# Macaron block: top-2 expert feed-forward, Mamba layer, expert feed-forward again

A Trainium2 kernel in raw Bass, and a series of changes to it. Each change is traced through the code, then its result is given.

The kernel runs 2048 tokens of width 128 through a routed expert layer (two of eight experts per token), a Mamba layer, and a second routed expert layer. Each expert layer walks 39 tiles of 128 routed rows with a ring of six: Pool gathers rows from DRAM, PE transposes and multiplies, ACT copies the gate weights and applies Gelu, DVE copies the up weights and forms the product, and Pool scatters the results. The Mamba layer works in four groups of 512 tokens and 16 states, with PE spreading rows into PSUM banks, ACT forming decays, DVE scanning and Pool multiplying. SP issues the plain loads and stores. Engines are ordered only by hand-counted semaphores: DMAs add 16, compute instructions normally add 1, and PSUM banks are reused by name under those counts.

## The inputs

The reference program's inputs, by name, type and shape:

~~~text
L0_attn_x: float32 [8, 256, 128]
L0_attn_W_in: float32 [256, 128]
L0_attn_W_conv: float32 [128, 1, 4]
L0_attn_b_conv: float32 [128]
L0_attn_W_xproj: float32 [32, 128]
L0_attn_W_dt: float32 [128, 128]
L0_attn_b_dt: float32 [128]
L0_attn_A_log: float32 [128, 16]
L0_attn_ln_gamma: float32 [128]
L0_attn_ln_beta: float32 [128]
L0_attn_W_out: float32 [128, 128]
L0_attn_b_out: float32 [128]
L0_ffn_gate_w: float32 [8, 128]
L0_ffn_gate_up_w: float32 [8, 1024, 128]
L0_ffn_down_w: float32 [8, 128, 512]
~~~

## The kernel

This version passes the check below. Parts that the changes do not touch are left out, as marked.

~~~python
from contextlib import ExitStack
import concourse.bass as bass
from concourse import mybir
ALU = mybir.AluOpType
ACT = mybir.ActivationFunctionType
AX = mybir.AxisListType
F32 = mybir.dt.float32
F32R = mybir.dt.float32r
BF16 = mybir.dt.bfloat16
I32 = mybir.dt.int32
I16 = mybir.dt.int16
U32 = mybir.dt.uint32
P = 128
B, L, D = 8, 256, 128
T = B * L
C = T // P
GROUPS, GC = 4, C // 4
GT = GC * P
E, F, TOPK = 8, 512, 2
FC = F // P
J = TOPK * C
NT = (T * TOPK - E) // P + E
RING = 6
UNROLL = 6
HEAD, TAIL = 6, 3
LOOPS = (NT - TAIL - HEAD) // UNROLL
TURN_AHEAD, DOWN_AFTER = 2, 2
X_SLOTS, W_SLOTS, H_SLOTS = 3, 3, 3
assert TURN_AHEAD == 2 and TURN_AHEAD < TAIL and DOWN_AFTER <= HEAD
PUT_AFTER = RING + TURN_AHEAD + DOWN_AFTER
PER_SLOT = tuple(len(range(r, NT, RING)) for r in range(RING))
HALVES = slice(0, F // 2), slice(F // 2, F)
GU = 2 * F
WCOLS = GU + FC * D
N = 16
TAPS = 4
PAD = TAPS
BLEN = L + PAD
EPS = 1e-5
BC_PARTS = 3
BCR = BC_PARTS * 2 * N
IN_BANK, Z_BANK, DECAY_BANK = 2, 4, 4
DT_BANK, BC_BANK = 6, 7
Y_AFTER = 2
PE_BC_AT, ACT_HI_AT, DVE_LO_AT, PE_DT_AT = 2, 5, 6, 5
ACT_ABS_AT, ACT_RELU_AT, ACT_EXP_AT, ACT_LN_AT = 7, 8, 10, 11
POOL_DELTA_AT, POOL_GATE_AT = 11, 12
Y_BANK = (0, 1, 7, 6)
TURN_BANK = 0
LOGITS_BANK = 2
CENTRED_BANK = 6
FAR = -3e38
START_BANK = 7
POOL_ADDS = 2
X_BANK, GATE_BANK, UP_BANK, RESULT_BANK = (0, 7), (1, 3), (2, 6), (4, 5)
SETUP_BANK = 3, 1, 7
SPARE_BANK = 1
B_LAG, C_LAG = 5, 4
JQ = 2
K_IDENT, K_CENTRE, K_GATE = 0, P, 2 * P
K_FIRST = K_GATE + E
K_TRI = K_FIRST + 8
K_IOTA = K_TRI + P // 2
K_TILES = K_IOTA + P * JQ // 2
K_BLOCK = K_TILES + NT * JQ // 2
K_TILE = K_BLOCK + J // 2
K_P = K_TILE + NT
K_SEL = K_P + 1
K_ORDER = K_SEL + 2 * N
K_COLS = K_ORDER + E
V_BCONV, V_BDT, V_GAMMA, V_BETA, V_CONV = 0, 1, 2, 3, 4
V_ALOG = V_CONV + TAPS
V_COLS = V_ALOG + N
M_INX, M_INZ, M_DT, M_OUT, M_BOUT, M_BC = 0, D, 2 * D, 3 * D, 4 * D, 5 * D
M_COLS = M_BC + BCR
assert GU == 2 * FC * D
assert HEAD + LOOPS * UNROLL == NT - TAIL and UNROLL % RING == 0 and UNROLL % 6 == 0
def past(value):
    return not isinstance(value, int) or value > 0
# ... lines 80 to 88 left out
def within(t):
    return not isinstance(t, int) or t < NT
def macaron_block(nc, x_in, experts_in, consts_in, vectors_in, mats_in, out):
    with ExitStack() as ctx:
        def sb(name, shape, dt=F32):
            return ctx.enter_context(nc.sbuf_tensor(name, shape, dt))
        def sem(name):
            return ctx.enter_context(nc.semaphore(name))
        xn_dram = [nc.dram_tensor(f"xn_rows_{l}", (T, D), F32).ap() for l in range(2)]
        y_dram = [nc.dram_tensor(f"expert_rows_{l}", (TOPK * T, D), F32).ap() for l in range(2)]
        ps = ctx.enter_context(nc.psum_tensor("ps", [P, 8, 512], F32))
        consts = sb("consts", [P, K_COLS])
        vectors = sb("vectors", [P, V_COLS])
        mats = sb("mats", [P, M_COLS])
        ident = consts[:, K_IDENT:K_IDENT + P]
        tri_b = consts[:, K_TRI:K_IOTA].bitcast(BF16)
        ones_b = sb("ones_b", [P, P], BF16)
        sel_r = sb("sel_r", [P, 2 * N], F32R)
        ones_f = sb("ones_f", [P, E])
        w_gate_up = sb("w_gate_up", [P, E, GU])
        w_now = sb("w_now", [P, W_SLOTS, GU])
        w_down = sb("w_down", [P, E, FC * D])
        ring_space = sb("ring_space", [P, 6 * GT])
        neg_half = sb("neg_half", [P, C])
        neg_one = sb("neg_one", [P, C])
        eps = sb("eps", [P, C])
        table_use = sb("table_use", [P, 4])
        conv_rows = sb("conv_rows", [P, TAPS, P])
        conv_w = sb("conv_w", [P, TAPS, P])
        flat_gate_up = w_gate_up[:].rearrange("p e w -> p (e w)")
        out_g = sb("out_g", [P, P])
        out_w = sb("out_w", [P, P])
        out_c = sb("out_c", [P, P])
        beta_b = sb("beta_b", [P, P])
        centred_gate = sb("centred_gate", [P, E])
        neg_a = sb("neg_a", [P, N])
        x = sb("x", [P, C, D])
        xn = sb("xn", [P, C, D])
        xnT = sb("xnT", [P, B, BLEN])
        stats = sb("stats", [P, C, 6])
        mv = sb("mv", [P, C, 2])
        var_e = sb("var_e", [P, C])
        rstd = sb("rstd", [P, C])
        yrstd = sb("yrstd", [P, C])
        var_y = sb("var_y", [P, C])
        shift = sb("shift", [P, C])
        neg_mean = sb("neg_mean", [P, C])
        shared = sb("shared", [P, 8 * GT])
        at_best = sb("at_best", [P, C, E])
# ... lines 138 to 156 left out
        JP = J // GROUPS
        PAIRS, PAIRS_G = J // JQ, JP // JQ
# ... lines 159 to 193 left out
        x_loaded = [sem(f"x_loaded_{g}") for g in range(GROUPS)]
        w_loaded, down_loaded = sem("w_loaded"), sem("down_loaded")
        dve_order, act_order, pool_order = sem("dve_order"), sem("act_order"), sem("pool_order")
        consts_ready = sem("consts_ready")
        setup_mm, setup_copied = sem("setup_mm"), sem("setup_copied")
        xnT_padded = sem("xnT_padded")
        var_ready, rstd_ready, shift_ready = sem("var_ready"), sem("rstd_ready"), sem("shift_ready")
        xn_ready = sem("xn_ready")
# ... lines 202 to 233 left out
        def spread(ap, axis, shape):
            return ap.unsqueeze(axis).to_broadcast(shape)
        def batch_pair(q):
            return xnT[:, 2 * q:2 * q + 2, PAD:BLEN]
        def y_bank(q):
            if isinstance(q, int):
                return ps[:, 7 - q % 2, :]
            return ps[:, bass.ds(q + 5, 1), :].rearrange("p o t -> p (o t)")
        def next_bank(q):
            if isinstance(q, int):
                return ps[:, 7 - (q + 1) % 2, :]
            return ps[:, bass.ds(q * -1 + 8, 1), :].rearrange("p o t -> p (o t)")
        def group_cols(q):
            return slice(q * GT, (q + 1) * GT) if isinstance(q, int) else bass.ds(q * GT, GT)
        def grp(g):
            return slice(g * GC, (g + 1) * GC)
        def wait_normalised(engine, s, g):
            engine.wait_ge(xn_ready, s * GROUPS + g + 1)
        def wait_output_added(engine, g):
            if g < POOL_ADDS:
                engine.wait_ge(out_added_pool, g + 1)
            else:
                engine.wait_ge(out_added, g - POOL_ADDS + 1)
        def add_output(engine, q, done):
            engine.wait_ge(out_scaled_s, q + 1)
            engine.tensor_tensor(x[:, grp(q), :].rearrange("p c d -> p (c d)"),
                                 x[:, grp(q), :].rearrange("p c d -> p (c d)"), out_scaled[:, q],
                                 ALU.add).then_inc(done, 1)
        block = ctx.enter_context(nc.Block())
        @block.sync
        def _(sp):
            sp.dma_start(consts[:, 0:K_FIRST], consts_in[:, 0:K_FIRST]).then_inc(consts_in_s, 16)
            for g in range(GROUPS):
                sp.dma_start(x[:, grp(g), :], x_in[:, grp(g), :]).then_inc(x_loaded[g], 16)
            sp.dma_start(consts[:, K_FIRST:K_COLS], consts_in[:, K_FIRST:K_COLS]).then_inc(consts_rest_s, 16)
            def load_down(experts):
                sp.dma_start(w_down[:, experts, :], experts_in[:, experts, GU:WCOLS]).then_inc(down_loaded, 16)
            for e in range(E):
                sp.dma_start(w_gate_up[:, e, :], experts_in[:, e, 0:GU]).then_inc(w_loaded, 16)
            for l in range(2):
                rows = xn_dram[l].rearrange("(p c) d -> p c d", p=P)
                y_rows = y_dram[l].rearrange("(p c k) d -> p c k d", k=TOPK, p=P)
                for g in range(GROUPS):
                    wait_normalised(sp, 2 * l, g)
                    sp.dma_start(rows[:, grp(g), :], xn[:, grp(g), :]).then_inc(xn_stored[g], 16)
                if l == 0:
                    load_down(slice(0, E // 2))
                    sp.wait_ge(gathered[0], 16)
                    load_down(slice(E // 2, E))
                    sp.dma_start(mats[:], mats_in).then_inc(mats_in_s, 16)
                    sp.dma_start(vectors[:], vectors_in).then_inc(vectors_in_s, 16)
                for r in range(RING):
                    sp.wait_ge(scattered[r], 16 * (l + 1) * PER_SLOT[r])
                for g in range(GROUPS):
                    sp.dma_start(ybuf[g], y_rows[:, grp(g)]).then_inc(y_loaded[g], 16)
            for g in range(GROUPS):
                sp.wait_ge(x_moved, GROUPS + g + 1)
                sp.dma_start(out[:, grp(g), :], x[:, grp(g), :]).then_inc(stored, 16)
            sp.wait_ge(stored, 16 * GROUPS)
        @block.gpsimd
        def _(pool):
            order = [0]
            def chain(ins):
                order[0] += 1
                ins.then_inc(pool_order, 1)
                pool.wait_ge(pool_order, order[0])
            pool.memset(ones_b[:], 1.0)
            pool.memset(ones_f[:], 1.0)
            pool.memset(picked[:, C, :], 0.0)
            pool.memset(neg_one[:], -1.0)
            pool.memset(eps[:], EPS)
            pool.memset(xnT[:, :, 0:PAD], 0.0).then_inc(xnT_padded, 1)
            chain(pool.memset(neg_half[:], -0.5))
            def rsqrt(s, g, groups=1):
                v = slice(g * GC, (g + groups) * GC)
                pool.wait_ge(var_ready, s * GROUPS + g + groups)
                pool.tensor_tensor(rstd[:, v], var_e[:, v], neg_half[:, v], ALU.pow).then_inc(rstd_ready, groups)
            def mean_shift(s, g, groups=1):
                v = slice(g * GC, (g + groups) * GC)
                pool.wait_ge(rstd_ready, s * GROUPS + g + groups)
                pool.tensor_tensor(shift[:, v], neg_mean[:, v], rstd[:, v], ALU.mult).then_inc(shift_ready, groups)
            def rsqrt_y(g):
                v = grp(g)
                pool.wait_ge(yvar_ready, g + 1)
                pool.tensor_tensor(yrstd[:, v], var_y[:, v], neg_half[:, v], ALU.pow).then_inc(yrstd_ready, 1)
            def ffn(l):
                t0 = l * NT
                def get(t):
                    r = t % RING
                    if t >= RING:
                        pool.wait_ge(x_turned, t0 + t - RING + 1)
                    pool.indirect_dma_start(
                        out=xg[:, r, :], out_offset=None, in_=xn_dram[l],
                        in_offset=bass.IndirectOffsetOnAxis(ap=get_i[:, t:t + 1].bitcast(U32), axis=0),
                        bounds_check=T - 1, oob_is_err=False).then_inc(gathered[r], 16)
                def put(t):
                    pool.wait_ge(y_ready, t0 + t + 1)
                    pool.indirect_dma_start(
                        out=y_dram[l], in_=ysb[:, t % RING, :], in_offset=None,
                        out_offset=bass.IndirectOffsetOnAxis(ap=put_i[:, t:t + 1].bitcast(U32), axis=0),
                        bounds_check=TOPK * T - 1, oob_is_err=False).then_inc(scattered[t % RING], 16)
# ... lines 335 to 344 left out
            def mamba():
# ... lines 346 to 350 left out
                pool.wait_ge(xn_ready, 2 * GROUPS)
                pool.tensor_tensor(x[:], x[:], spread(out_c[:], 1, [P, C, D]), ALU.add).then_inc(cb_added, 1)
                pool.wait_ge(cb_added, 1)
                def add_delta(q):
                    pool.tensor_tensor(delta[:, group_cols(q)], delta[:, group_cols(q)], soft, ALU.add
                                       ).then_inc(delta_ready, 1)
                def gate_delta(q):
                    pool.tensor_tensor(gate[:, group_cols(q)], gate[:, group_cols(q)], delta[:, group_cols(q)], ALU.mult
                                       ).then_inc(dg_ready, 1)
                def before(q, n):
                    if n == POOL_DELTA_AT:
                        pool.wait_ge(log_done, q + 2)
                    if n == POOL_GATE_AT:
                        pool.wait_ge(delta_ready, q + 2)
                def prepare(q, n):
                    if n == POOL_DELTA_AT:
                        add_delta(q + 1)
                    if n == POOL_GATE_AT:
                        gate_delta(q + 1)
                def step(k, n, ring_new):
# ... lines 371 to 374 left out
                    pool.tensor_tensor(hc[:, n % 4, :], hs[:, n % 4, :], c_row[:, n % 4, :],
                                       ALU.mult).then_inc(hc_ready, 1)
                for n in range(N):
                    before(0, n)
# ... lines 379 to 403 left out
        def _(act):
            def copy_turned(s, g):
                act.wait_ge(xn_turned, s * GROUPS + g + 1)
                nc.scalar.copy(batch_pair(g), ps[:, TURN_BANK + g % 2, :].rearrange("p (b t) -> p b t", b=2)
                               ).then_inc(xnT_ready, 1)
            order = [0]
            def normalise(s, g):
                act.wait_ge(shift_ready, (GROUPS if s else 0) + g + 1)
                if s:
                    act.wait_ge(xn_stored[g], 16)
                for c in range(g * GC, (g + 1) * GC):
                    i = nc.scalar.activation(xn[:, c, :], x[:, c, :], ACT.Identity, bias=shift[:, c:c + 1],
                                             scale=rstd[:, c:c + 1])
                i.then_inc(xn_ready, 1)
# ... lines 418 to 431 left out
            def load_table(function, i):
                nc.scalar.activation(table_use[:, i:i + 1], consts[:, 0:1], function)
            def row_ids(l):
                act.wait_ge(in_tile_ready, l + 1)
                nc.scalar.activation(ids_rhs[:, 1], in_tile[:], ACT.Copy, scale=consts[:, K_P:K_P + 1]).then_inc(rows_ready, 1)
            def second_weight(l):
                act.wait_ge(ldiff_ready, l + 1)
                nc.scalar.activation(e2[:], ldiff[:], ACT.Exp).then_inc(e2_ready, 1)
            def ffn(l):
                t0 = l * NT
                def x_copy(t, slot):
                    act.wait_ge(x_turned, t0 + t + 1)
                    if past(t0 + t - X_SLOTS + 1):
                        act.wait_ge(up_done, t0 + t - X_SLOTS + 1)
                    nc.scalar.copy(xT[:, slot % X_SLOTS, :], ps[:, X_BANK[slot % 2], 0:P]).then_inc(xT_ready, 1)
                def read_expert(t, slot):
                    act.reg_load(act_expert[slot % UNROLL], weights_i[0:1, bass.ds(t, 1)])
                def gate_weights(t, slot):
                    at = act.snap(act_expert[slot % UNROLL], min_val=0, max_val=E - 1) * GU
                    if past(t0 + t - W_SLOTS + 1):
                        act.wait_ge(gate_done, t0 + t - W_SLOTS + 1)
                    act.wait_ge(w_loaded, 16 * E)
                    nc.scalar.copy(w_now[:, slot % W_SLOTS, 0:F], flat_gate_up[:, bass.ds(at, F)]).then_inc(w_gate_ready, 1)
                def act_gelu(t, slot):
                    act.wait_ge(gate_done, t0 + t + 1)
                    if past(t0 + t - 1):
                        act.wait_ge(hact_done, 2 * (t0 + t - 1))
                    for half in HALVES:
                        nc.scalar.activation(gelu[:, slot % 2, half], ps[:, GATE_BANK[slot % 2], half], ACT.Gelu
                                             ).then_inc(gelu_done, 1)
                def step(i, slot, rounds):
                    if within(i + TURN_AHEAD + 1):
                        read_expert(i + TURN_AHEAD + 1, slot + TURN_AHEAD + 1)
                    act_gelu(i, slot)
                    if within(i + TURN_AHEAD):
                        gate_weights(i + TURN_AHEAD, slot + TURN_AHEAD)
                        x_copy(i + TURN_AHEAD, slot + TURN_AHEAD)
                act.wait_ge(experts_ready, l + 1)
                for t in range(TURN_AHEAD + 1):
                    read_expert(t, t)
                for t in range(TURN_AHEAD):
                    gate_weights(t, t)
                load_table(ACT.Gelu, 2 + l)
                for t in range(TURN_AHEAD):
                    x_copy(t, t)
                tile_steps(act, step)
            def mamba():
                def input_silu(q):
                    act.wait_ge(conv_done, q + 1)
                    if q >= 2:
                        act.wait_ge(gate_ready, q - 1)
                    nc.scalar.activation(silu[:, q % 2, :], ps[:, IN_BANK + q % 2, :], ACT.Silu,
                                         bias=vectors[:, V_BCONV:V_BCONV + 1]).then_inc(silu_done, 1)
                def bc_hi(q, bank):
                    nc.scalar.copy(bc[:, group_cols(q)], bank[0:BCR]).then_inc(bc_hi_done, 1)
                def dt_abs(q, bank):
                    nc.scalar.activation(soft, bank, ACT.Abs, bias=vectors[:, V_BDT:V_BDT + 1])
                def dt_positive(q, bank):
                    nc.scalar.activation(delta[:, group_cols(q)], bank, ACT.Relu, bias=vectors[:, V_BDT:V_BDT + 1]
                                         ).then_inc(dt_read, 1)
                def soft_exp(q):
                    nc.scalar.activation(soft, soft, ACT.Exp, scale=-1.0).then_inc(exp_done, 1)
                def soft_log(q):
                    nc.scalar.activation(soft, soft, ACT.Ln, bias=1.0).then_inc(log_done, 1)
# ... lines 496 to 545 left out
                def decay(q, n):
                    from_delta = delta[:, bass.ds(q * GT, GT)].rearrange("p (b t) -> p b t", b=2)[:, :, 1:L]
                    to = ps[:, DECAY_BANK + n % 2, :].rearrange("p (b t) -> p b t", b=2)[:, :, 1:L]
                    nc.scalar.activation(to, from_delta, ACT.Exp, scale=neg_a[:, n:n + 1]).then_inc(decay_ready, 1)
# ... lines 550 to 608 left out
        def _(pe):
            def keep_clock(n, bank=SPARE_BANK):
                for _ in range(n):
                    pe.matmul(ps[:, bank, :], ones_b[:], spread(ones_b[:], 1, [P, F // P, P]), start=True, stop=True)
            def turn_group(s, g):
                if s == 0:
                    pe.wait_ge(x_loaded[g], 16)
                elif s == 1:
                    wait_normalised(pe, s, g)
                else:
                    wait_output_added(pe, g)
                if g >= 2:
                    pe.wait_ge(xnT_ready, s * GROUPS + g - 1)
                rows = xn if s == 1 else x
                for c in range(GC):
                    t = pe.transpose(ps[:, TURN_BANK + g % 2, c * P:(c + 1) * P], rows[:, g * GC + c, :], ident)
                t.then_inc(xn_turned, 1)
            flat_down = w_down[:].rearrange("p e w -> p (e w)")
            def centre_gate():
                pe.matmul(ps[:, CENTRED_BANK, 0:E], consts[:, K_CENTRE:K_CENTRE + P], consts[:, K_GATE:K_GATE + E],
                          start=True, stop=True).then_inc(gate_centred, 1)
            def logits(l, g):
                pe.wait_ge(xnT_ready, 2 * l * GROUPS + g + 1)
                for c in range(GC):
                    at = 2 * g + c // 2, PAD + (c % 2) * P
                    m = pe.matmul(ps[:, LOGITS_BANK, (g * GC + c) * E:(g * GC + c + 1) * E],
                                  xnT[:, at[0], at[1]:at[1] + P], centred_gate[:], start=True, stop=True)
                m.then_inc(logits_ready, 1)
# ... lines 637 to 663 left out
                def turn_x(t, slot, n):
                    r = slot % RING
                    pe.wait_ge(gathered[r], (l * PER_SLOT[r] + n + 1) * 16)
                    if past(t0 + t - 1):
                        pe.wait_ge(xT_ready, t0 + t - 1)
                    pe.transpose(ps[:, X_BANK[slot % 2], 0:P], xg[:, r, :], ident).then_inc(x_turned, 1)
                def through_w(bank, slot, first):
                    for f in range(FC):
                        m = pe.matmul(ps[:, bank, f * P:(f + 1) * P],
                                      w_now[:, slot % W_SLOTS, first + f * P:first + (f + 1) * P],
                                      xT[:, slot % X_SLOTS, :], start=True, stop=True)
                    return m
# ... lines 676 to 681 left out
                def up(t, slot):
                    pe.wait_ge(w_up_ready, t0 + t + 1)
                    if past(t0 + t - 1):
                        pe.wait_ge(hact_done, 2 * (t0 + t - 1))
                    through_w(UP_BANK[slot % 2], slot, F).then_inc(up_done, 1)
# ... lines 687 to 696 left out
                def read_expert(t, slot):
                    pe.reg_load(weights_reg[slot % UNROLL], weights_i[0:1, bass.ds(t, 1)])
                def weights_at(slot, width):
                    return pe.snap(weights_reg[slot % UNROLL], min_val=0, max_val=E - 1) * width
# ... lines 701 to 723 left out
            def mamba():
# ... lines 725 to 733 left out
                def through_w_z(q):
                    if q >= 2:
                        pe.wait_ge(gate_ready, q - 1)
                    pe.matmul(ps[:, Z_BANK + q % 2, :], mats[:, M_INZ:M_INZ + D], batch_pair(q),
                              start=True, stop=True).then_inc(z_done, 1)
                def through_w_bc(q, bank):
                    pe.matmul(bank[0:BCR], mats[:, M_BC:M_BC + BCR], gate[:, group_cols(q)],
                              start=True, stop=True).then_inc(bc_made, 1)
                def through_w_dt(q, bank):
                    pe.matmul(bank, mats[:, M_DT:M_DT + D], gate[:, group_cols(q)],
                              start=True, stop=True).then_inc(dt_made, 1)
                setup()
                pe.wait_ge(x_moved, 1)
                pe.wait_ge(setup_copied, 3)
                keep_clock(12)
                turn_group(1, 0)
                convolve(0)
# ... lines 751 to 763 left out
                def spread_b(q, n, first=False):
                    if not first:
                        pe.wait_ge(bx_ready, q * N + n - 1)
                    pe.matmul(ps[:, n % 2, :], sel_r[0:BCR, n:n + 1].to_broadcast([BCR, P]),
                              bc[0:BCR, bass.ds(q * GT, GT)], start=True, stop=True).then_inc(b_spread, 1)
                def spread_c(q, n, first=False):
                    if not first:
                        pe.wait_ge(c_copied, q * N + n - 1)
                    pe.matmul(ps[:, 2 + n % 2, :], sel_r[0:BCR, N + n:N + n + 1].to_broadcast([BCR, P]),
                              bc[0:BCR, bass.ds(q * GT, GT)], start=True, stop=True).then_inc(c_spread, 1)
                def spread_ahead(q, n):
                    spread_b(q + (n + B_LAG) // N, (n + B_LAG) % N)
                    spread_c(q + (n + C_LAG) // N, (n + C_LAG) % N)
# ... lines 777 to 810 left out
                def y_rows(q):
                    pe.wait_ge(yT_ready, q + 1)
                    for c in range(GC):
                        m = pe.transpose(ps[:, Y_BANK[q], c * P:(c + 1) * P], y_chunk(q, c), ident)
                    m.then_inc(y_turned, 1)
                def through_w_out(q):
                    for c in range(GC):
                        m = pe.matmul(ps[:, 2 + q, c * P:(c + 1) * P], y_chunk(q, c), out_w[:], start=True, stop=True)
                    m.then_inc(out_done, 1)
                def y_chunk(q, c):
                    return xnT[:, 2 * q + c // 2, PAD + (c % 2) * P:PAD + (c % 2 + 1) * P]
# ... lines 822 to 827 left out
                        y_rows(2)
                    if n == N - 1:
                        pe.wait_ge(c_copied, GROUPS * N)
                        through_w_out(0)
                    sum_states(GROUPS - 1, n, False)
                    if n + B_LAG < N:
                        spread_b(GROUPS - 1, n + B_LAG)
                    if n + C_LAG < N:
                        spread_c(GROUPS - 1, n + C_LAG)
                through_w_out(1)
                pe.wait_ge(h_ready, GROUPS * N)
                through_w_out(2)
                y_rows(GROUPS - 1)
                through_w_out(3)
                pe.wait_ge(yvar_ready, 2)
                keep_clock(4, Y_BANK[1])
                turn_group(2, 0)
                logits(1, 0)
                turn_group(2, 1)
                turn_group(2, 2)
                logits(1, 1)
                turn_group(2, 3)
                logits(1, 2)
                logits(1, 3)
                keep_clock(12, START_BANK)
            weights_reg = [pe.alloc_register(f"weights_{r}") for r in range(UNROLL)]
            pe.wait_ge(xnT_padded, 1)
            keep_clock(12, START_BANK)
            pe.wait_ge(consts_in_s, 16)
            centre_gate()
            for g in range(GROUPS + 1):
                if g < GROUPS:
                    turn_group(0, g)
                if g == 1:
                    pe.wait_ge(centred_copied, 1)
                if g:
                    logits(0, g - 1)
            keep_clock(4, START_BANK)
            pe.wait_ge(consts_rest_s, 16)
            keep_clock(6, START_BANK)
            prefix(0)
            keep_clock(10)
            onehot(0)
            ffn(0)
            mamba()
            prefix(1)
            keep_clock(10)
            onehot(1)
            ffn(1)
        @block.vector
        def _(dve):
            order = [0]
            def chain(ins):
                order[0] += 1
                ins.then_inc(dve_order, 1)
                dve.wait_ge(dve_order, order[0])
            def statistics(rows, g, ready_sem, var=var_e, negate=False):
                for c in range(GC):
                    i = dve.bn_stats(stats[:, g * GC + c, :], rows(c))
                chain(i)
                for c in range(GC):
                    i = dve.bn_aggr(mv[:, g * GC + c, :], stats[:, g * GC + c, :])
                chain(i)
                if negate:
                    dve.tensor_tensor(neg_mean[:, grp(g)], mv[:, grp(g), 0], neg_one[:, grp(g)], ALU.mult)
                dve.tensor_tensor(var[:, grp(g)], mv[:, grp(g), 1], eps[:, grp(g)], ALU.add).then_inc(ready_sem, 1)
            def input_statistics(g, negate=False):
                statistics(lambda c: x[:, g * GC + c, :], g, var_ready, negate=negate)
            def normalise(s, g):
                dve.wait_ge(rstd_ready, s * GROUPS + g + 1)
                if s:
                    dve.wait_ge(xn_stored[g], 16)
                for c in range(g * GC, (g + 1) * GC):
                    i = dve.tensor_scalar(xn[:, c, :], x[:, c, :], mv[:, c, 0:1], rstd[:, c:c + 1],
                                          ALU.subtract, ALU.mult)
                i.then_inc(xn_ready, 1)
            def route(l):
                shape = [P, C, E]
                rows = ps[:, LOGITS_BANK, 0:C * E].rearrange("p (c e) -> p c e", e=E)
                def take(rows, k):
                    chain(dve.tensor_reduce(best[:, k], rows, AX.X, ALU.max))
                    chain(dve.tensor_tensor(at_best[:], rows, spread(best[:, k], 2, shape), ALU.is_equal))
                    chain(dve.tensor_tensor(place[:], at_best[:], spread(consts[:, K_ORDER:K_ORDER + E], 1, shape), ALU.mult))
                    chain(dve.tensor_reduce(first[:], place[:], AX.X, ALU.min))
                    chain(dve.tensor_tensor(top[:, k], place[:], spread(first[:], 2, shape), ALU.is_equal))
                dve.wait_ge(logits_ready, (l + 1) * GROUPS)
                take(rows, 0)
                chain(dve.scalar_tensor_tensor(out=second_lg[:], in0=top[:, 0], scalar=FAR, in1=rows,
                                               op0=ALU.mult, op1=ALU.add))
                take(second_lg[:], 1)
                dve.tensor_tensor(picked[:, 0:C, :], top[:, 0], top[:, 1], ALU.add).then_inc(picked_ready, 1)
                dve.tensor_tensor(ldiff_raw[:], best[:, 1], best[:, 0], ALU.subtract)
                if l:
# ... lines 921 to 923 left out
                with nc.allow_low_precision(reason="whole numbers up to 5000"):
                    chain(dve.tensor_scalar(ntile[:], counts, float(P - 1), None, ALU.add))
                chain(dve.tensor_scalar(ntile[:], ntile[:], -P, None, ALU.bitwise_and))
                chain(dve.tensor_tensor_scan(tile_end[:], ones_f[:], ntile[:], 0.0, ALU.mult, ALU.add))
                chain(dve.tensor_tensor(base[:], tile_end[:], ntile[:], ALU.subtract))
                chain(dve.tensor_tensor(slot[:], spread(base[:], 1, [P, C, E]),
                                        ps[:, 3, 0:C * E].rearrange("p (c e) -> p c e", e=E), ALU.add))
                chain(dve.tensor_tensor(prod[:], top[:], spread(slot[:], 1, [P, TOPK, C, E]), ALU.mult))
                with nc.allow_low_precision(reason="one term of the sum is not 0, and it is a whole number"):
                    chain(dve.tensor_reduce(slot_i[:].rearrange("p (k c) -> p k c", k=TOPK), prod[:], AX.X, ALU.add))
                dve.tensor_scalar(slot_row[:], slot_i[:], P - 1, None, ALU.bitwise_and)
                chain(dve.tensor_scalar(slot_tile[:], slot_i[:], -P, None, ALU.bitwise_and))
                def blocks(ap, n):
                    return spread(ap.rearrange("p (a j) -> p a j", j=JQ), 2, [P, ap.shape[1] // JQ, n, JQ])
                dve.tensor_tensor(in_tile[:], spread(tile_x, 1, [P, PAIRS, NT, JQ]), blocks(slot_tile[:], NT),
                                  ALU.is_equal).then_inc(in_tile_ready, 1)
                dve.wait_ge(in_tile_ready, l + 1)
                dve.tensor_tensor(ids_rhs[:, 0], in_tile[:], blocks(block_b, NT), ALU.mult)
                for g in range(GROUPS):
                    dve.tensor_tensor(in_row[:, g * PAIRS_G:(g + 1) * PAIRS_G], spread(iota_x, 1, [P, PAIRS_G, P, JQ]),
                                      blocks(slot_row[:, g * JP:(g + 1) * JP], P), ALU.is_equal).then_inc(onehot_ready, 1)
                dve.wait_ge(rstd_ready, (2 * l + 1) * GROUPS)
                dve.tensor_tensor(ldiff[:], ldiff_raw[:], rstd[:], ALU.mult).then_inc(ldiff_ready, 1)
                chain(dve.tensor_tensor(le_end[:], spread(consts[:, K_TILE:K_TILE + NT], 2, [P, NT, E]),
                                        spread(tile_end[:], 1, [P, NT, E]), ALU.is_ge))
                dve.wait_ge(onehot_used, (l + 1) * GROUPS)
                chain(dve.tensor_scalar(put_f[:], ps[:, 4, NT:2 * NT], float(J), float(J * P), ALU.mult, ALU.add))
                chain(dve.tensor_tensor(put_i[:], put_f[:], ps[:, 4, 0:NT], ALU.add))
                dve.tensor_scalar(get_i[:], put_i[:], 1, T - 1, ALU.logical_shift_right, ALU.bitwise_and).then_inc(index_ready, 1)
                chain(dve.tensor_reduce(exp_f[:], le_end[:], AX.X, ALU.add))
                dve.tensor_scalar(weights_i[:], exp_f[:], float(E - 1), None, ALU.min).then_inc(experts_ready, 1)
            def second_weights(l):
                dve.wait_ge(e2_ready, l + 1)
                chain(dve.tensor_scalar(den[:], e2[:], 1.0, None, ALU.add))
                chain(dve.reciprocal(den[:], den[:]))
                dve.tensor_scalar(half_w[:, 0], den[:], 0.5, None, ALU.mult)
                chain(dve.tensor_tensor(half_w[:, 1], den[:], e2[:], ALU.mult))
                dve.tensor_scalar(half_w[:, 1], half_w[:, 1], 0.5, None, ALU.mult).then_inc(half_w_ready, 1)
            def setup():
                dve.wait_ge(mats_in_s, 16)
                dve.wait_ge(vectors_in_s, 16)
                for k in range(TAPS):
                    dve.tensor_scalar(conv_rows[:, k, :], mats[:, M_INX:M_INX + D], vectors[:, V_CONV + k:V_CONV + k + 1],
                                      None, ALU.mult)
                dve.tensor_scalar(out_g[:], mats[:, M_OUT:M_OUT + D], vectors[:, V_GAMMA:V_GAMMA + 1], None, ALU.mult)
                dve.tensor_copy(beta_b[:], vectors[:, V_BETA:V_BETA + 1].to_broadcast([P, P])).then_inc(consts_ready, 1)
                dve.wait_ge(setup_mm, 3)
                dve.tensor_tensor(out_c[:], ps[:, SETUP_BANK[2], 0:P], mats[:, M_BOUT:M_BOUT + D], ALU.add
                                  ).then_inc(setup_copied, 1)
            def ffn(l):
                t0 = l * NT
                def read_expert(t, slot):
                    dve.reg_load(dve_expert[slot % UNROLL], weights_i[0:1, bass.ds(t, 1)])
                def up_weights(t, slot):
                    at = dve.snap(dve_expert[slot % UNROLL], min_val=0, max_val=E - 1) * GU
                    if past(t0 + t - W_SLOTS + 1):
                        dve.wait_ge(up_done, t0 + t - W_SLOTS + 1)
                    dve.wait_ge(w_loaded, 16 * E)
                    dve.tensor_copy(w_now[:, slot % W_SLOTS, F:GU], flat_gate_up[:, bass.ds(at + F, F)]).then_inc(w_up_ready, 1)
                def h_act(t, slot):
                    dve.wait_ge(up_done, t0 + t + 1)
                    if past(t0 + t - H_SLOTS + 1):
                        dve.wait_ge(down_done, t0 + t - H_SLOTS + 1)
                    for i, half in enumerate(HALVES):
                        dve.wait_ge(gelu_done, 2 * (t0 + t) + i + 1)
                        dve.tensor_tensor(hact[:, slot % H_SLOTS, half], ps[:, UP_BANK[slot % 2], half],
                                          gelu[:, slot % 2, half], ALU.mult).then_inc(hact_done, 1)
                def y_copy(t, slot, n):
                    r = slot % RING
# ... lines 993 to 996 left out
                def step(i, slot, rounds):
                    if within(i + TURN_AHEAD + 1):
                        read_expert(i + TURN_AHEAD + 1, slot + TURN_AHEAD + 1)
                    h_act(i, slot)
# ... lines 1001 to 1012 left out
            def add_experts(l, g):
# ... lines 1014 to 1020 left out
                dve.wait_ge(y_scaled, l * GROUPS + g + 1)
                dve.tensor_tensor(x[:, grp(g), :], x[:, grp(g), :], ybuf[g][:, :, 0, :], ALU.add).then_inc(x_moved, 1)
                dve.wait_ge(x_moved, l * GROUPS + g + 1)
            def mamba():
                def gate_product(q):
                    dve.wait_ge(silu_done, q + 1)
                    dve.wait_ge(z_done, q + 1)
                    dve.tensor_tensor(gate[:, q * GT:(q + 1) * GT], ps[:, Z_BANK + q % 2, :], silu[:, q % 2, :],
                                      ALU.mult).then_inc(gate_ready, 1)
                def bc_lo(q, bank):
                    dve.wait_ge(bc_hi_done, q + 1)
                    part = bc[0:2 * N, group_cols(q)]
                    dve.tensor_tensor(part, bank[0:2 * N], part.bitcast(F32), ALU.subtract).then_inc(bc_ready, 1)
# ... lines 1034 to 1048 left out
                dve.wait_ge(log_done, 1)
                dve.tensor_tensor(delta[:, 0:GT], delta[:, 0:GT], soft, ALU.add).then_inc(delta_ready, 1)
                dve.wait_ge(delta_ready, 1)
                dve.tensor_tensor(gate[:, 0:GT], gate[:, 0:GT], delta[:, 0:GT], ALU.mult).then_inc(dg_ready, 1)
                for bank in range(2):
                    gate_product(2 + bank)
                    dve.wait_ge(gate_ready, 3 + bank)
                    dve.memset(ps[:, DECAY_BANK + bank, 0:GT:L], 0.0).then_inc(decay_padded, 1)
                def y_add(q, bank=None):
                    dve.wait_ge(hc_summed, (q + 1) * N)
                    at = xnT[:, bass.ds(q * 2, 2), PAD:BLEN]
                    dve.tensor_tensor(at, (y_bank(q) if bank is None else bank).rearrange("p (b t) -> p b t", b=2), at,
                                      ALU.add).then_inc(yT_ready, 1)
                def b_times_input(q, n, ring_new=False):
                    dve.wait_ge(b_spread, q * N + n + 1)
                    if not ring_new:
                        dve.wait_ge(h_ready, q * N + n - 3)
                    dve.tensor_tensor(bx[n % 4], ps[:, n % 2, :], gate[:, bass.ds(q * GT, GT)],
                                      ALU.mult).then_inc(bx_ready, 1)
                def scan(q, n, first):
                    k = q * N + n
# ... lines 1070 to 1073 left out
                    dve.tensor_tensor_scan(hs[:, n % 4, :], ps[:, DECAY_BANK + n % 2, :], bx[n % 4], 0.0,
                                           ALU.mult, ALU.add).then_inc(h_ready, 1)
                def prepare(q, n):
                    if n == DVE_LO_AT:
                        bc_lo(q + 1, next_bank(q))
# ... lines 1079 to 1105 left out
                def y_statistics(q):
                    dve.wait_ge(y_turned, q + 1)
                    statistics(lambda c: ps[:, Y_BANK[q], c * P:(c + 1) * P], q, yvar_ready, var_y)
                y_statistics(0)
                y_statistics(1)
                y_add(GROUPS - 1)
                y_statistics(2)
                y_statistics(3)
                wait_output_added(dve, 0)
                input_statistics(0, True)
                add_output(dve, 2, out_added)
                add_output(dve, 3, out_added)
                wait_output_added(dve, 1)
                input_statistics(1, True)
                wait_output_added(dve, 2)
                input_statistics(2, True)
                wait_output_added(dve, 3)
            dve_expert = [dve.alloc_register(f"dve_expert_{r}") for r in range(UNROLL)]
            dve.wait_ge(xnT_padded, 1)
            for g in range(GROUPS):
                dve.wait_ge(x_loaded[g], 16)
                input_statistics(g, True)
            dve.wait_ge(consts_rest_s, 16)
            dve.wait_ge(xnT_padded, 1)
            route(0)
            ffn(0)
            second_weights(0)
            dve.tensor_copy(sel_r[:], consts[:, K_SEL:K_SEL + 2 * N])
            setup()
            mamba()
            route(1)
            second_weights(1)
            ffn(1)
            for g in range(GROUPS):
                add_experts(1, g)
_INS = ["x_rows", "experts", "consts", "vectors", "mats"]
def _constants(gate_w):
# ... lines 1143 to 1145 left out
    def halved(rows):
        bits = np.ascontiguousarray(np.broadcast_to(rows, (P, rows.shape[-1])), np.float32).view(np.uint32) >> 16
        return bits.astype(np.uint16).view(np.float32)
    k[:, K_TRI:K_IOTA] = halved((i[:, None] < i[None, :]).astype(np.float32))
    k[:, K_IOTA:K_TILES] = halved(np.repeat(np.arange(P), JQ))
    k[:, K_TILES:K_BLOCK] = halved(np.repeat(P * np.arange(NT), JQ))
# ... lines 1152 to 1157 left out
    k[:, K_GATE:K_GATE + E] = gate_w.T
    k[0:2 * 2 * N, K_SEL:K_SEL + 2 * N] = (i[0:2 * 2 * N, None] % (2 * N)) == np.arange(2 * N)
    return k
def kernel(**inputs):
# ... lines 1162 to 1179 left out
    args = [nc.dram_tensor(f"in_{k}", arrays[k].shape, mybir.dt.from_np(arrays[k].dtype), kind="ExternalInput").ap()
            for k in _INS]
    args.append(nc.dram_tensor("out_rows", (P, C, D), F32, kind="ExternalOutput").ap())
# ... lines 1183 to 1186 left out
~~~

## The check

Each version is built for the chip and then run in the instruction-level simulator with its race detector on. The run must end, and the outputs must be finite and agree with the reference within bounds. A version can fail by a data race (a PSUM bank conflict among them), a semaphore race, a deadlock, NaN or inf, wrong values, a read of memory that it has not written, or a refusal by the build. The simulator fills memory that was never written with NaN and refuses most reads of bytes that still belong to an earlier tile.

## Change 1, to the kernel above

This one passes the check and is taken as given; a later change starts from it.

~~~diff
--- before.py
+++ after.py
@@ -49,6 +49,7 @@
 TURN_BANK = 0
 LOGITS_BANK = 2
 CENTRED_BANK = 6
+WITH_ROWS = 6
 FAR = -3e38
 START_BANK = 7
 POOL_ADDS = 2
@@ -266,10 +267,12 @@
             for g in range(GROUPS):
                 sp.dma_start(x[:, grp(g), :], x_in[:, grp(g), :]).then_inc(x_loaded[g], 16)
             sp.dma_start(consts[:, K_FIRST:K_COLS], consts_in[:, K_FIRST:K_COLS]).then_inc(consts_rest_s, 16)
+            def load_expert(e):
+                sp.dma_start(w_gate_up[:, e, :], experts_in[:, e, 0:GU]).then_inc(w_loaded, 16)
             def load_down(experts):
                 sp.dma_start(w_down[:, experts, :], experts_in[:, experts, GU:WCOLS]).then_inc(down_loaded, 16)
-            for e in range(E):
-                sp.dma_start(w_gate_up[:, e, :], experts_in[:, e, 0:GU]).then_inc(w_loaded, 16)
+            for e in range(WITH_ROWS):
+                load_expert(e)
             for l in range(2):
                 rows = xn_dram[l].rearrange("(p c) d -> p c d", p=P)
                 y_rows = y_dram[l].rearrange("(p c k) d -> p c k d", k=TOPK, p=P)
@@ -277,6 +280,8 @@
                     wait_normalised(sp, 2 * l, g)
                     sp.dma_start(rows[:, grp(g), :], xn[:, grp(g), :]).then_inc(xn_stored[g], 16)
                 if l == 0:
+                    for e in range(WITH_ROWS, E):
+                        load_expert(e)
                     load_down(slice(0, E // 2))
                     sp.wait_ge(gathered[0], 16)
                     load_down(slice(E // 2, E))
@@ -300,8 +305,6 @@
             pool.memset(ones_b[:], 1.0)
             pool.memset(ones_f[:], 1.0)
             pool.memset(picked[:, C, :], 0.0)
-            pool.memset(neg_one[:], -1.0)
-            pool.memset(eps[:], EPS)
             pool.memset(xnT[:, :, 0:PAD], 0.0).then_inc(xnT_padded, 1)
             chain(pool.memset(neg_half[:], -0.5))
             def rsqrt(s, g, groups=1):
@@ -464,8 +467,8 @@
                         read_expert(i + TURN_AHEAD + 1, slot + TURN_AHEAD + 1)
                     act_gelu(i, slot)
                     if within(i + TURN_AHEAD):
+                        x_copy(i + TURN_AHEAD, slot + TURN_AHEAD)
                         gate_weights(i + TURN_AHEAD, slot + TURN_AHEAD)
-                        x_copy(i + TURN_AHEAD, slot + TURN_AHEAD)
                 act.wait_ge(experts_ready, l + 1)
                 for t in range(TURN_AHEAD + 1):
                     read_expert(t, t)
@@ -843,6 +846,7 @@
                 keep_clock(4, Y_BANK[1])
                 turn_group(2, 0)
                 logits(1, 0)
+                keep_clock(6, Y_BANK[1])
                 turn_group(2, 1)
                 turn_group(2, 2)
                 logits(1, 1)
@@ -889,8 +893,8 @@
                     i = dve.bn_aggr(mv[:, g * GC + c, :], stats[:, g * GC + c, :])
                 chain(i)
                 if negate:
-                    dve.tensor_tensor(neg_mean[:, grp(g)], mv[:, grp(g), 0], neg_one[:, grp(g)], ALU.mult)
-                dve.tensor_tensor(var[:, grp(g)], mv[:, grp(g), 1], eps[:, grp(g)], ALU.add).then_inc(ready_sem, 1)
+                    dve.tensor_scalar(neg_mean[:, grp(g)], mv[:, grp(g), 0], -1.0, None, ALU.mult)
+                dve.tensor_scalar(var[:, grp(g)], mv[:, grp(g), 1], EPS, None, ALU.add).then_inc(ready_sem, 1)
             def input_statistics(g, negate=False):
                 statistics(lambda c: x[:, g * GC + c, :], g, var_ready, negate=negate)
             def normalise(s, g):
@@ -1121,7 +1125,6 @@
                 input_statistics(2, True)
                 wait_output_added(dve, 3)
             dve_expert = [dve.alloc_register(f"dve_expert_{r}") for r in range(UNROLL)]
-            dve.wait_ge(xnT_padded, 1)
             for g in range(GROUPS):
                 dve.wait_ge(x_loaded[g], 16)
                 input_statistics(g, True)
~~~

## Change 2, to the kernel above

~~~diff
--- before.py
+++ after.py
@@ -889,8 +889,8 @@
                     i = dve.bn_aggr(mv[:, g * GC + c, :], stats[:, g * GC + c, :])
                 chain(i)
                 if negate:
-                    dve.tensor_tensor(neg_mean[:, grp(g)], mv[:, grp(g), 0], neg_one[:, grp(g)], ALU.mult)
-                dve.tensor_tensor(var[:, grp(g)], mv[:, grp(g), 1], eps[:, grp(g)], ALU.add).then_inc(ready_sem, 1)
+                    dve.tensor_scalar(neg_mean[:, grp(g)], mv[:, grp(g), 0], -1.0, None, ALU.mult)
+                dve.tensor_scalar(var[:, grp(g)], mv[:, grp(g), 1], EPS, None, ALU.add).then_inc(ready_sem, 1)
             def input_statistics(g, negate=False):
                 statistics(lambda c: x[:, g * GC + c, :], g, var_ready, negate=negate)
             def normalise(s, g):
@@ -1121,7 +1121,6 @@
                 input_statistics(2, True)
                 wait_output_added(dve, 3)
             dve_expert = [dve.alloc_register(f"dve_expert_{r}") for r in range(UNROLL)]
-            dve.wait_ge(xnT_padded, 1)
             for g in range(GROUPS):
                 dve.wait_ge(x_loaded[g], 16)
                 input_statistics(g, True)
~~~

The change computes `neg_mean` and `var` in `statistics` with immediates instead of the `neg_one` and `eps` buffers, and removes the vector engine's first wait on `xnT_padded`. Two things are to be checked: whether everything `input_statistics` reads before `route(0)` is ordered by `x_loaded` or `dve_order`, and whether the remaining `xnT_padded` wait orders the Pool memsets before `route(0)` uses `ones_f` and `picked`.

`input_statistics(g, True)` follows `dve.wait_ge(x_loaded[g], 16)`, the full increment of the DMA that fills `x[:, grp(g), :]`. `bn_stats` reads those rows, the first `chain(i)` waits on `dve_order` before `bn_aggr` reads `stats`, and the second waits before the two `tensor_scalar` lines read `mv`. With `-1.0` and `EPS` as immediates, `mv` is their only tensor input. No byte written by Pool is read in this loop, so it needs no Pool semaphore.

Pool issues its memsets of `ones_b`, `ones_f`, `picked`, `neg_one` and `eps`, then the one of `xnT` that adds 1 to `xnT_padded`. The Trainium skill, "GPSIMD Engine Reference", states that each core goes on only after its share of an instruction and that completion needs all eight cores, so this count covers the memsets before it. DVE still waits for it after `consts_rest_s`, ahead of `route(0)`, whose `tensor_tensor_scan` reads `ones_f`. `route` writes `picked[:, 0:C, :]`, disjoint from the memset's `picked[:, C, :]`.

Verdict: it passes the check.

Result: the version passed the check.

## Change 3, on top of change 1

This one passes the check and is taken as given; a later change starts from it.

~~~diff
--- before.py
+++ after.py
@@ -111,8 +111,6 @@
         w_down = sb("w_down", [P, E, FC * D])
         ring_space = sb("ring_space", [P, 6 * GT])
         neg_half = sb("neg_half", [P, C])
-        neg_one = sb("neg_one", [P, C])
-        eps = sb("eps", [P, C])
         table_use = sb("table_use", [P, 4])
         conv_rows = sb("conv_rows", [P, TAPS, P])
         conv_w = sb("conv_w", [P, TAPS, P])
~~~

## Change 4, to the kernel above

~~~diff
--- before.py
+++ after.py
@@ -1121,7 +1121,6 @@
                 input_statistics(2, True)
                 wait_output_added(dve, 3)
             dve_expert = [dve.alloc_register(f"dve_expert_{r}") for r in range(UNROLL)]
-            dve.wait_ge(xnT_padded, 1)
             for g in range(GROUPS):
                 dve.wait_ge(x_loaded[g], 16)
                 input_statistics(g, True)
~~~

The change removes the vector engine's wait on `xnT_padded` that stood before the first `input_statistics` loop. Two things are to be checked: whether the later `xnT_padded` wait orders the Pool memset of `ones_f` before its use in `route(0)`, and whether the Pool memsets of `neg_one` and `eps` are ordered before `statistics` reads those buffers.

Pool's first instructions are memsets of `ones_b`, `ones_f`, `picked`, `neg_one` and `eps`, followed by the memset of `xnT` that adds 1 to `xnT_padded`. The wait on `xnT_padded` after `consts_rest_s` still stands ahead of `route(0)`, so `ones_f` is set before the `tensor_tensor_scan` there reads it. That place holds.

`input_statistics(g, True)` runs before that wait. For group 0 DVE has waited for `x_loaded[0]`, raised by a DMA that SP issues without any wait on Pool, and then twice on `dve_order`, raised by DVE itself. With `negate` true its next instruction multiplies `mv[:, grp(g), 0]` by `neg_one[:, grp(g)]`. No semaphore that DVE has waited on in this block comes from Pool, directly or through SP, so the memset of `neg_one` and this read are unordered. The two engines run independent streams, and the read can come while the buffer is still unwritten.

The `var` line has the same fault with `eps`, but it is issued one instruction later, so `neg_one` is met first. This is a data race on `neg_one`.

Verdict: it fails with a data race.

Result: the version failed with a data race.

~~~text
RaceCondition: Single-core race (core 0)
READ(neg_one) without proper synchronization with prior op WRITE(neg_one) which is Pool instruction #8, but this READ is only synchronized with Pool instructions through #4.
Prior Instruction I-121 :  PL Memset out=[dt.float32@neg_one_set:[[16, 128], [1, 16]]] mode=Const constant=3212836864 
Current Instruction I-4794 : DVE TensorTensor wait:S[dve_order]>=2 out=[dt.float32@neg_mean_set:[[16, 128], [1, 4]]] in=[dt.float32@mv_set:[[32, 128], [2, 4]], dt.float32@neg_one_set:[[16, 128], [1, 4]]] op=AluOpType.mult 
~~~

## Change 5, on top of change 3

~~~diff
--- before.py
+++ after.py
@@ -844,7 +844,6 @@
                 keep_clock(4, Y_BANK[1])
                 turn_group(2, 0)
                 logits(1, 0)
-                keep_clock(6, Y_BANK[1])
                 turn_group(2, 1)
                 turn_group(2, 2)
                 logits(1, 1)
~~~

The change removes the `keep_clock(6, Y_BANK[1])` call between `logits(1, 0)` and `turn_group(2, 1)` on the tensor engine. Two things are to be checked: whether the transposes of `turn_group(2, 1)` into `TURN_BANK + 1` are ordered after the `y_statistics(1)` reads of that bank, and whether no later instruction depends on data or a semaphore increment from the removed matmuls.

`turn_group(2, 1)` writes `TURN_BANK + 1`, bank 1, which is also `Y_BANK[1]`. `y_statistics(1)` reads that bank with `bn_stats`, passes two `chain(i)` waits and then adds the second count to `yvar_ready`. PE executes `pe.wait_ge(yvar_ready, 2)` ahead of `keep_clock(4, Y_BANK[1])`, and so ahead of the transposes. `keep_clock` holds no wait, so removing one call takes no ordering away. The source rows are still guarded by `wait_output_added(pe, 1)`, which needs `out_added_pool` at 2.

The six removed matmuls write products of `ones_b` over 4 × 128 = 512 columns with `start=True`, and carry no `then_inc`. The remaining `keep_clock(4, Y_BANK[1])` issues the same matmul, and between it and `turn_group(2, 1)` PE writes only banks 0 and 2. Bank 1 therefore holds the same values and written-bits as with the call in place. The four transposes then cover all 512 columns, and `copy_turned(2, 1)` reads the bank only at `xn_turned` 10. Nothing consumes the removed products, and every semaphore count is unchanged.

Verdict: it passes the check.

Result: the version passed the check.
